# A change to a kernel

A Trainium2 kernel in raw Bass. Each change is traced through the code before it is run; then its result is given, and at the end why.

## The inputs

From the reference program:

~~~python
kernel_name = 'mk_perceiver_d4_seqx_r4_8d9d63'
~~~

The reference program's inputs, by name, type and shape:

~~~text
x: float32 [16, 64, 256]
ctx_1024: float32 [16, 1601, 256]
mask_Bx1x1xS2_fk0: float32 [16, 1, 1, 1601]
mask_BxS2_ik0: int32 [16, 1601]
L0_xattn_Wq: float32 [256, 256]
L0_xattn_bq: float32 [256]
L0_xattn_Wk: float32 [256, 256]
L0_xattn_bk: float32 [256]
L0_xattn_Wv: float32 [256, 256]
L0_xattn_bv: float32 [256]
L0_xattn_Wo: float32 [256, 256]
L0_xattn_bo: float32 [256]
L0_attn_qkv_w: float32 [768, 256]
L0_attn_proj_w: float32 [256, 256]
L0_attn_proj_b: float32 [256]
L0_attn_slopes: float32 [16]
L0_ffn_gate_w: float32 [64, 256]
L0_ffn_gate_bias: float32 [64]
L0_ffn_Wg: float32 [64, 176, 256]
L0_ffn_Wu: float32 [64, 176, 256]
L0_ffn_Wd: float32 [64, 256, 176]
L0_ffn_Sg: float32 [352, 256]
L0_ffn_Su: float32 [352, 256]
L0_ffn_Sd: float32 [256, 352]
L1_xattn_Wq: float32 [256, 256]
L1_xattn_bq: float32 [256]
L1_xattn_Wk: float32 [256, 256]
L1_xattn_bk: float32 [256]
L1_xattn_Wv: float32 [256, 256]
L1_xattn_bv: float32 [256]
L1_xattn_Wo: float32 [256, 256]
L1_xattn_bo: float32 [256]
L1_attn_Wq: float32 [256, 1024]
L1_attn_Wk: float32 [256, 1024]
L1_attn_Wv: float32 [256, 1024]
L1_attn_Wo: float32 [1024, 256]
L1_ffn_fast_b: float32 [16, 16]
L1_ffn_w_fc: float32 [1024, 256]
L1_ffn_w_proj: float32 [256, 1024]
L1_ffn_u: float32 [1024, 16]
L1_ffn_v: float32 [16, 256]
L1_ffn_gate: float32 []
L2_xattn_Wq: float32 [256, 256]
L2_xattn_bq: float32 [256]
L2_xattn_Wk: float32 [256, 256]
L2_xattn_bk: float32 [256]
L2_xattn_Wv: float32 [256, 256]
L2_xattn_bv: float32 [256]
L2_xattn_Wh: float32 [256, 256]
L2_xattn_bh: float32 [256]
L2_attn_lower_bound: float32 [256]
L2_attn_W_in: float32 [256, 768]
L2_attn_b_in: float32 [768]
L2_attn_W_out: float32 [256, 256]
L2_attn_b_out: float32 [256]
L2_attn_gamma: float32 [256]
L2_attn_beta: float32 [256]
L2_ffn_router_w: float32 [256, 14]
L2_ffn_w1: float32 [14, 256, 512]
L2_ffn_b1: float32 [14, 512]
L2_ffn_w2: float32 [14, 512, 256]
L2_ffn_b2: float32 [14, 256]
L3_xattn_Wq: float32 [256, 256]
L3_xattn_bq: float32 [256]
L3_xattn_Wk: float32 [256, 256]
L3_xattn_bk: float32 [256]
L3_xattn_Wv: float32 [256, 256]
L3_xattn_bv: float32 [256]
L3_xattn_Wo: float32 [256, 256]
L3_xattn_bo: float32 [256]
L3_attn_Wq: float32 [256, 256]
L3_attn_bq: float32 [256]
L3_attn_Wk: float32 [256, 256]
L3_attn_bk: float32 [256]
L3_attn_Wv: float32 [256, 256]
L3_attn_bv: float32 [256]
L3_ffn_W1: float32 [1024, 256]
L3_ffn_b1: float32 [1024]
L3_ffn_W2: float32 [256, 1024]
L3_ffn_b2: float32 [256]
L3_ffn_scale: float32 []
~~~

## The kernel

This version passes the check below. Parts that the changes do not touch are left out, as marked.

~~~python
# ... lines 1 to 3 stand in the diff
from concourse import mybir
F32 = mybir.dt.float32
I32 = mybir.dt.int32
F32R = mybir.dt.float32r
ALU = mybir.AluOpType
ACT = mybir.ActivationFunctionType
AX = mybir.AxisListType
P = 128
B, S, D = 16, 64, 256
TOK = B * S
TILES = TOK // P
KC = D // P
HALF = 512
CTX = 1601
HEADS = 16
PAIRS = HEADS // 2
# ... lines 20 to 24 left out
def stage(nc, names):
    sems = [nc.alloc_semaphore(f"{n}_{nc.next_id()}") for n in names.split()]
    with ExitStack() as mem:
        block = mem.enter_context(nc.Block())
        yield (block, *sems)
    nc.clear_and_free_semaphores(sems)
    nc.all_engine_barrier()
def spread(ap, shape):
    return ap.to_broadcast(list(shape))
class Net:
    def __init__(self, nc, dram, ctx):
        self.nc, self.dram = nc, dram
        self.ctx = ctx
        self.x = self.sb("x_tok", [P, TILES, D])
        self.xnT = self.sb("xnT", [P, KC, TOK])
        self.actT = self.sb("actT", [P, KC, TOK])
        self.ident = self.sb("ident", [P, P])
        self.stack2 = self.sb("stack2", [P, S])
        self.ones = self.sb("ones", [P, P])
# ... lines 44 to 49 stand in the diff
    @contextmanager
    def eight_chunks(self, name):
        narrow = self.actT
        with self.nc.sbuf_tensor(name, [P, 8, TOK], F32) as self.actT:
            yield
# ... lines 55 to 60 stand in the diff
    nc, d = net.nc, net.dram
    with stage(nc, "loaded eps_set") as (block, loaded, eps_set):
        @block.sync
        def _(sp):
            sp.dma_start(net.x[:], d["x"].rearrange("(t p) n -> p t n", p=P)).then_inc(loaded, 16)
            sp.dma_start(net.ident[:], d["ident"]).then_inc(loaded, 16)
            sp.dma_start(net.stack2[:], d["stack2"]).then_inc(loaded, 16)
            sp.dma_start(net.parity[:], d["parity"]).then_inc(loaded, 16)
            sp.dma_start(net.swap[:], d["swap16"]).then_inc(loaded, 16)
            sp.wait_ge(loaded, 80)
        @block.vector
        def _(dve):
# ... lines 73 to 79 stand in the diff
        stats = net.sb(tag + "_stats", [P, TILES, 6], ctx=mem)
        mv = net.sb(tag + "_mv", [P, TILES, 2], ctx=mem)
        std = net.sb(tag + "_std", [P, TILES], ctx=mem)
# ... lines 83 to 93 stand in the diff
                nc.vector.bn_stats(stats[:, t, :], src[:, t, :]).then_inc(chain, 1)
            for t in range(TILES):
                dve.wait_ge(chain, t + 1)
                nc.vector.bn_aggr(mv[:, t, :], stats[:, t, :]).then_inc(stats_ready, 1)
            dve.wait_ge(std_ready, 1)
            nc.vector.reciprocal(rstd[:], std[:]).then_inc(chain, 1)
            dve.wait_ge(chain, TILES + 1)
            for t in range(TILES):
                nc.vector.tensor_scalar(xn[:, t, :], src[:, t, :], mv[:, t, 0:1], rstd[:, t:t + 1],
                                        ALU.subtract, ALU.mult).then_inc(xn_ready, 1)
        @block.scalar
# ... lines 105 to 119 stand in the diff
            for t in range(TILES):
                pe.wait_ge(xn_ready, t + 1)
                for c in range(KC):
# ... lines 123 to 218 stand in the diff
    WINDOW = 48
    GROUPS = [(0, 4), (4, 7), (7, 10), (10, 13)]
    KEYS = [(lo * P, min(hi * P, CTX)) for lo, hi in GROUPS]
    CYCLES = 8
    EVEN = CTX + CTX % 2
# ... lines 224 to 226 left out
    names = ("w_in bias_in raw_in0 raw_in1 w_high w_low high_done low_done pad_set mask_in0 mask_in1 side_set shift_set "
             "sums_set q_staged m_full max_done z_step z_ready z_turned nm_ready s_full exp_done k_full k_taken v_full "
             "v_taken pv_full o_taken den_full inverted out_ready")
    with ExitStack() as mem, stage(nc, names) as (
# ... lines 231 to 233 left out
        raw_in, mask_in = (raw_in0, raw_in1), (mask_in0, mask_in1)
        wh = net.sb(tag + "_wh", [P, 2, KC, D], F32R, ctx=mem)
        wl = net.sb(tag + "_wl", [P, 2, KC, D], F32R, ctx=mem)
        col = net.sb(tag + "_bk", [P, KC], ctx=mem)
# ... lines 238 to 240 left out
        kT = net.sb(tag + "_kT", [P, KC, CTX], ctx=mem)
# ... lines 242 to 263 left out
        def inside(b):
            return 0 <= b < B
# ... lines 266 to 293 left out
        def _(sp):
# ... lines 295 to 298 left out
            def load_masks(b, u):
                rows = m_rows[bass.ds(b, 1)].rearrange("o r n -> r (o n)")
                for j in range(4):
                    sp.dma_start(side[32 * j:32 * j + 2, u, 0:CTX].bitcast(F32), rows).then_inc(mask_in[u], 16)
            load_context(0, 0)
            load_context(0, 1)
            sp.dma_start(col[:], d[bk]).then_inc(bias_in, 16)
            sp.dma_start(bvb[:], spread(d[bv], (P, D))).then_inc(bias_in, 16)
            if masked:
                sp.wait_ge(side_set, 1)
                load_masks(0, 0)
                load_masks(1, 1)
# ... lines 311 to 316 stand in the diff
                    load_context(b + 2, k)
                if masked:
                    sp.wait_ge(s_full, CYCLES * b + CYCLES)
                    load_masks(b + 2, b % 2)
        @block.gpsimd
        def _(pool):
            def split_low(b, u, k):
                pool.wait_ge(high_done, 2 * b + k + 1)
                nc.gpsimd.tensor_tensor(cl[:, u, k, 0:CTX], staged(b, k), ch[:, u, k, 0:CTX], ALU.subtract).then_inc(low_done, 1)
            for k in range(KC):
                split_low(0, 0, k)
            if masked:
# ... lines 329 to 337 left out
        def _(pe):
# ... lines 339 to 415 left out
            def attend(u, c, e, bank):
# ... lines 417 to 425 left out
            def cycle(b, u, c, g):
                k = CYCLES * b + 4 * c + g
                half = 2 * b + c
                mine, other = sets[g % 2], sets[1 - g % 2]
# ... lines 430 to 434 left out
                if inside(mb):
                    wait_free(*before(b, c, g))
                    maxima(mb, mu, mc, mg, other)
                pb, pu = (b, u) if c else (b - 1, 1 - u)
                first = 0
                if g == 0 and inside(pb):
                    pe.wait_ge(exp_done, 4 * k + 1 if inside(b) else 4 * B * CYCLES)
                    if c == 1:
                        pe.wait_ge(v_taken, VALUES * pb + VALUES)
                    attend(pu, 1 - c, 0, mine[0])
                    first = 1
                if inside(b + 1):
# ... lines 447 to 452 stand in the diff
                    pe.wait_ge(z_ready, half + 2)
                    nc.tensor.transpose(mine[3][:, 0:P], z[:].rearrange("p j r -> p (j r)").bitcast(F32),
                                        net.ident[:]).then_inc(z_turned, 1)
                if g == 1 and c == 0 and inside(b - 1):
                    if inside(b):
                        pe.wait_ge(exp_done, 4 * k + 4)
                    pe.wait_ge(o_taken, 4 * half)
                    nc.tensor.matmul(mine[3][:, 0:KC * S], net.swap[:], den[:].rearrange("p c s -> p (c s)"), start=True,
                                     stop=True).then_inc(den_full, 1)
                piece = value_piece(b, u, c, g)
                if piece and inside(piece[0]):
# ... lines 464 to 471 stand in the diff
                        cycle(b, u, c, g)
            pe.wait_ge(w_low, 1)
            pe.wait_ge(pad_set, 2)
            pe.wait_ge(shift_set, 2 + masked)
# ... lines 476 to 478 left out
        def _(dve):
            def take_max(b, u, c, g, src, cycle_no):
                unit = cycle_no + 5
                lo, hi = KEYS[g]
                dve.wait_ge(m_full, unit + 1)
                nc.vector.tensor_reduce(pm[:, c, :, g], src[:, :, 0:hi - lo], AX.X, ALU.max).then_inc(max_done, 1)
                if g < 3:
                    return
                half = 2 * b + c
# ... lines 488 to 493 left out
            def take_output(half, c, bank, divided):
                dve.wait_ge(pv_full, half + 1)
                after(dve, out_ready, divided, B)
                for e in range(2):
                    src = bank[:, e * S:(e + 1) * S]
# ... lines 499 to 526 left out
            def one(b, u):
                for c in range(KC):
                    for g in range(4):
                        k = CYCLES * b + 4 * c + g
                        half = 2 * b + c
                        mine = sets[g % 2]
                        mb, mu, mc, mg = max_unit(b, u, c, g)
                        if inside(mb):
                            take_max(mb, mu, mc, mg, net.quads[1 - g % 2], k)
                        pb = b if c else b - 1
                        if g == 1 and c == 0 and inside(b - 1):
# ... lines 538 to 547 stand in the diff
            nc.vector.memset(z[:].bitcast(F32), 0.0).then_inc(shift_set, 1)
            if masked:
                dve.wait_ge(shift_set, 2)
                nc.vector.memset(z[:, :, 0:2].bitcast(F32), 1.0).then_inc(shift_set, 1)
            nc.vector.memset(ch[:, :, :, CTX:EVEN].bitcast(F32), 0.0).then_inc(pad_set, 1)
            nc.vector.memset(cl[:, :, :, CTX:EVEN].bitcast(F32), 0.0).then_inc(pad_set, 1)
            dve.wait_ge(w_high, 1)
            nc.vector.tensor_tensor(wl[:], raw_w, wh[:], ALU.subtract).then_inc(w_low, 1)
# ... lines 556 to 561 left out
        def _(act):
            def one(b, u):
                for c in range(KC):
                    for g in range(4):
                        k = CYCLES * b + 4 * c + g
                        half = 2 * b + c
                        mine = sets[g % 2]
# ... lines 569 to 574 left out
                        if inside(b + 1):
                            lo, hi = KEYS[g]
                            act.wait_ge(k_full, k + 9)
                            nc.scalar.activation(kT[:, c, lo:hi], mine[1 if g == 0 and inside(b if c else b - 1) else 0][:, 0:hi - lo],
                                                 ACT.Identity, bias=col[:, c:c + 1]).then_inc(k_taken, 1)
                        if g == 3 and inside(b + c):
                            act.wait_ge(z_turned, half + 2)
                            nc.scalar.activation(nm[:, 1 - c], mine[3][:, 0:P], ACT.Copy).then_inc(nm_ready, 1)
                        if g == 2 and inside(b + 2):
                            split_high(b + 2, u, c)
            def split_high(b, u, k):
                act.wait_ge(raw_in[k], 16 * b + 16)
                nc.scalar.activation(ch[:, u, k, 0:CTX], staged(b, k), ACT.Copy).then_inc(high_done, 1)
            act.wait_ge(w_in, 32)
            nc.scalar.activation(wh[:], raw_w, ACT.Copy).then_inc(w_high, 1)
            for k in range(KC):
# ... lines 591 to 603 stand in the diff
    with ExitStack() as mem, stage(nc, "wq_in wk_in tab_in full taken rotated") as (
            block, wq_in, wk_in, tab_in, full, taken, rotated):
        w = net.sb(tag + "_w", [P, 4, KC, chunks * P], ctx=mem)
        tabs = net.sb(tag + "_rope", [P, 2, S], ctx=mem)
        part = net.sb(tag + "_part", [P, 2, 2, HALF], ctx=mem)
        @block.sync
        def _(sp):
            for n in range(4):
                sp.dma_start(w[:, n], d[wts[n]].rearrange("(c p) n -> p c n", p=P)).then_inc((wq_in, wk_in)[n // 2], 16)
            sp.dma_start(tabs[:], d[tag + "_rope"]).then_inc(tab_in, 16)
# ... lines 614 to 626 left out
        def _(dve):
            dve.wait_ge(tab_in, 16)
            for n, (t, c, h) in enumerate(UNITS):
                dve.wait_ge(full, n + 1)
                if n >= 2:
                    dve.wait_ge(rotated, n - 1)
                for r in range(2):
                    nc.vector.tensor_tensor(part[:, n % 2, r].rearrange("p (b s) -> p b s", s=S),
                                            net.bank(2 * (n % 4) + r).rearrange("p (b s) -> p b s", s=S),
                                            spread(tabs[:, r:r + 1], (P, B // 2, S)), ALU.mult).then_inc(taken, 1)
        @block.gpsimd
        def _(pool):
            for n, (t, c, h) in enumerate(UNITS):
# ... lines 640 to 646 stand in the diff
    names = ("w_in tab_in xb_ready kb_ready q_ready s_full biased maxed soft p_ready turned pt_ready v_full v_ready "
             "o_full o_ready added inverted summed act_done zeroed bias_ready")
    with ExitStack() as mem, stage(nc, names) as (
            block, w_in, tab_in, xb_ready, kb_ready, q_ready, s_full, biased, maxed, soft, p_ready, turned, pt_ready,
            v_full, v_ready, o_full, o_ready, added, inverted, summed, act_done, zeroed, bias_ready):
        w = net.sb(tag + "_wv", [P, KC, F], ctx=mem)
        xb = net.sb(tag + "_xb", [P, 2, KC, 2, S], ctx=mem)
        qb = net.sb(tag + "_qb", [P, 2, chunks, 2, S], ctx=mem)
        kb = net.sb(tag + "_kb", [P, 2, chunks, S], ctx=mem)
        v2 = net.sb(tag + "_v", [P, 2, F], ctx=mem)
        bias = net.sb(tag + "_bias", [P, PAIRS, S], ctx=mem)
# ... lines 658 to 661 left out
        sums = net.sb(tag + "_sum", [P, PAIRS], ctx=mem)
# ... lines 663 to 670 left out
        def inside(b):
            return not isinstance(b, int) or 0 <= b < B
        def steps(eng, step):
            step(0, 0)
            with eng.Fori(0, (B - 4) // 2) as i:
                for u in range(2):
                    step(2 * i + 1 + u, (1 + u) % 2)
            for b in range(B - 3, B):
                step(b, b % 2)
        @block.sync
        def _(sp):
            sp.dma_start(w[:], d[wv].rearrange("(c p) n -> p c n", p=P)).then_inc(w_in, 16)
            sp.dma_start(dist[:], d[tag + "_dist"]).then_inc(tab_in, 16)
# ... lines 684 to 689 stand in the diff
            with pool.Fori(0, B // 2) as i:
                for u in range(2):
                    b = 2 * i + u
                    pool.wait_ge(s_full, 1 + b)
                    nc.gpsimd.tensor_copy(kb[:, u], kT[:, :, bass.ds(b * S, S)]).then_inc(kb_ready, 1)
                    pool.wait_ge(v_full, 1 + b)
                    for c in range(2):
                        nc.gpsimd.tensor_copy(xb[:, u, :, c, :], net.xnT[:, :, bass.ds(b * S, S)]).then_inc(xb_ready, 1)
        @block.tensor
        def _(pe):
            def scores(b, u):
                pe.wait_ge(q_ready, 2 * b + 2)
                pe.wait_ge(kb_ready, b + 1)
                pe.wait_ge(biased, 2 * b + 2)
                for hp in range(PAIRS):
                    c, r = hp * width // P, hp * width % P
                    dst = s_ps[:, hp * S:(hp + 1) * S] if width == P else net.bank(r // width)[:, c * S:(c + 1) * S]
# ... lines 707 to 803 left out
        def _(act):
            def queries(b, u):
                act.wait_ge(s_full, b + 1)
                for e in range(2):
                    at = 2 * (width // P) + e
                    nc.scalar.activation(qb[:, u, :, e, :], qT[:, :, bass.ds(b * S, S)], ACT.Copy,
                                         scale=net.parity[:, at:at + 1]).then_inc(q_ready, 1)
# ... lines 811 to 836 left out
def causal_attention(net, tag):
    nc, d = net.nc, net.dram
    names = "w_in xb_ready qk_full qk_ready v_full v_ready s_full chain p_ready turned pt_ready o_full added"
    with ExitStack() as mem, stage(nc, names) as (
            block, w_in, xb_ready, qk_full, qk_ready, v_full, v_ready, s_full, chain, p_ready, turned, pt_ready,
            o_full, added):
        w = net.sb(tag + "_w", [P, 3, KC, D], ctx=mem)
        cols = net.sb(tag + "_cols", [P, 2, KC], ctx=mem)
        bvb = net.sb(tag + "_bv", [P, D], ctx=mem)
        mask = net.sb(tag + "_mask", [P, P], ctx=mem)
# ... lines 847 to 854 left out
        def _(sp):
            for n, name in enumerate(("L3_attn_Wq", "L3_attn_Wk", "L3_attn_Wv")):
                sp.dma_start(w[:, n], d[name].rearrange("(c p) n -> p c n", p=P)).then_inc(w_in, 16)
            sp.dma_start(cols[:, 0], d["L3_attn_bq"]).then_inc(w_in, 16)
            sp.dma_start(cols[:, 1], d["L3_attn_bk"]).then_inc(w_in, 16)
            sp.dma_start(bvb[:], spread(d["L3_attn_bv"], (P, D))).then_inc(w_in, 16)
            sp.dma_start(mask[:], d["causal"]).then_inc(w_in, 16)
        @block.gpsimd
        def _(pool):
            with pool.Fori(0, TILES) as t:
                pool.wait_ge(v_full, t + 1)
                nc.gpsimd.tensor_copy(xb[:], net.xnT[:, :, bass.ds(t * P, P)]).then_inc(xb_ready, 1)
# ... lines 867 to 936 left out
def route_groups(net, tag, rwT):
    nc, d = net.nc, net.dram
    E, G, K = 64, 8, 8
# ... lines 940 to 942 left out
        gb = net.sb(tag + "_gb", [P, E], ctx=mem)
# ... lines 944 to 955 left out
        def _(sp):
            sp.dma_start(w[:], d["gate_wT"].rearrange("(c p) n -> p c n", p=P)).then_inc(w_in, 16)
            sp.dma_start(gb[:], spread(d["gate_bias"], (P, E))).then_inc(w_in, 16)
            sp.dma_start(tri[:], spread(d["tri8"].unsqueeze(0), (P, G, G))).then_inc(w_in, 16)
# ... lines 960 to 973 left out
        def _(act):
            act.wait_ge(logits, 1)
            nc.scalar.activation(score[:].rearrange("p t e -> p (t e)"), net.bank(0), ACT.Sigmoid).then_inc(sig, 1)
# ... lines 977 to 1017 left out
def route_top1(net, tag, rwT):
    nc, d = net.nc, net.dram
    E = 14
# ... lines 1021 to 1031 left out
        def _(sp):
            sp.dma_start(w[:], d["router_w"].rearrange("(c p) n -> p c n", p=P)).then_inc(w_in, 16)
            sp.dma_start(tri[:], spread(d["tri14"].unsqueeze(0), (P, E, E))).then_inc(w_in, 16)
# ... lines 1035 to 1048 left out
        def _(act):
            act.wait_ge(shifted, 1)
            nc.scalar.activation(pr[:], pr[:], ACT.Exp).then_inc(ex, 1)
# ... lines 1052 to 1090 left out
        w_in = (w_in0, w_in1)
        w = net.sb(tag + "_w", [P, 2, WIDTH], ctx=mem)
# ... lines 1093 to 1259 left out
        def _(sp):
            sp.dma_start(w[:], d[name].rearrange("(t p) n -> p t n", p=P)).then_inc(w_in, 16)
# ... lines 1262 to 1294 left out
        def _(act):
            for c in range(cols // P):
                for h in range(0, tiles, 4):
                    n = c * -(-tiles // 4) + h // 4
                    z = min(h + 4, tiles)
                    act.wait_ge(turned, n + 1)
                    nc.scalar.activation(out[:, c, h * P:z * P], net.bank(n % 8)[:, 0:(z - h) * P], ACT.Copy).then_inc(taken, 1)
def bit_hidden(net, tag, wfcT):
    nc, d = net.nc, net.dram
    R = 16
# ... lines 1305 to 1314 left out
        def _(sp):
            sp.dma_start(vT[:], d["L1_ffn_vT"].rearrange("(c p) n -> p c n", p=P)).then_inc(w_in, 16)
            sp.dma_start(fbT[:], d["L1_ffn_fbT"]).then_inc(w_in, 16)
            sp.dma_start(uT[:], d["L1_ffn_uT"]).then_inc(w_in, 16)
            sp.dma_start(gate[:], spread(d["L1_ffn_gate"], (R, 1))).then_inc(w_in, 16)
# ... lines 1320 to 1338 left out
        def _(act):
            for n in range(16):
                act.wait_ge(made, n + 1)
                if n >= 2:
                    act.wait_ge(squared, n - 1)
                nc.scalar.activation(r[:, n % 2], net.bank(n % 8), ACT.Relu).then_inc(relu_done, 1)
# ... lines 1345 to 1358 left out
def scan_mixer(net, tag, y):
    nc, d = net.nc, net.dram
    names = "w_in made taken chain pchain u_ready p_ready out_ready turned y_taken"
    with ExitStack() as mem, stage(nc, names) as (
            block, w_in, made, taken, chain, pchain, u_ready, p_ready, out_ready, turned, y_taken):
        w = net.sb(tag + "_w", [P, KC, 6 * P], ctx=mem)
        bcols = net.sb(tag + "_b", [P, 6], ctx=mem)
# ... lines 1366 to 1379 left out
        def _(sp):
            sp.dma_start(w[:], d["L2_attn_W_in"].rearrange("(c p) n -> p c n", p=P)).then_inc(w_in, 16)
            sp.dma_start(bcols[:], d["L2_attn_b_in"]).then_inc(w_in, 16)
            sp.dma_start(lb[:], d["L2_attn_lb"]).then_inc(w_in, 16)
# ... lines 1384 to 1401 left out
        def _(act):
            act.wait_ge(w_in, 48)
            for n in range(12):
                c, tok = n // 2, slice((n % 2) * HALF, (n % 2 + 1) * HALF)
                act.wait_ge(made, n + 1)
                nc.scalar.activation(net.actT[:, c, tok], net.bank(n % 8), ACT.Silu if c < 2 else ACT.Sigmoid,
                                     bias=bcols[:, c:c + 1]).then_inc(taken, 1)
# ... lines 1409 to 1458 left out
def lora_hidden(net, tag, gm, e2):
    nc, d = net.nc, net.dram
    names = "w_in chain picked ev_made ev_taken e_ready c_made c_taken made taken g_made g_taken"
    R = 64
    with ExitStack() as mem, stage(nc, names) as (
            block, w_in, chain, picked, ev_made, ev_taken, e_ready, c_made, c_taken, made, taken, g_made, g_taken):
        w = net.sb(tag + "_w", [P, KC, 1024], ctx=mem)
        b1 = net.sb(tag + "_b1", [P, 8], ctx=mem)
        scale = net.sb(tag + "_scale", [R, 1], ctx=mem)
# ... lines 1468 to 1475 left out
        def _(sp):
            sp.dma_start(w[:], d["L3_ffn_W1T"].rearrange("(c p) n -> p c n", p=P)).then_inc(w_in, 16)
            sp.dma_start(b1[:], d["L3_ffn_b1"]).then_inc(w_in, 16)
            sp.dma_start(scale[:], spread(d["L3_ffn_scale"], (R, 1))).then_inc(w_in, 16)
            sp.dma_start(own[:], d["own_batch"]).then_inc(w_in, 16)
            sp.dma_start(m4[:], d["m4"]).then_inc(w_in, 16)
# ... lines 1482 to 1510 left out
        def _(act):
            act.wait_ge(w_in, 80)
            for n in range(16):
                act.wait_ge(made, n + 1)
                nc.scalar.activation(net.actT[:, n // 2, (n % 2) * HALF:(n % 2 + 1) * HALF], net.bank(n % 8), ACT.Gelu,
                                     bias=b1[:, n // 2:n // 2 + 1]).then_inc(taken, 1)
        @block.vector
        def _(dve):
            for n, first in enumerate(FIRST):
                for c in range(KC):
                    src = net.xnT[:, c].rearrange("p (b s) -> p b s", s=S)[:, :, first:first + 7:2]
# ... lines 1522 to 1541 left out
def heads_reshaped(net, tag, scratch):
    nc, d = net.nc, net.dram
    names = "turned taken stored loaded turned_back taken_back"
    with ExitStack() as mem, stage(nc, names) as (block, turned, taken, stored, loaded, turned_back, taken_back):
# ... lines 1546 to 1548 left out
        def _(sp):
            for t in range(TILES):
                sp.wait_ge(taken, t + 1)
                for e in range(2):
                    sp.dma_start(scratch[2 * t + e].rearrange("h s f -> s h f"),
                                 a[e * S:(e + 1) * S, t, :].rearrange("p (h f) -> p h f", f=16)).then_inc(stored, 16)
            sp.wait_ge(stored, 32 * TILES)
            flat = scratch.rearrange("b h s f -> (b h s f)").rearrange("(t p n) -> p t n", p=P, n=D)
            sp.dma_start(r[:], flat).then_inc(loaded, 16)
# ... lines 1558 to 1571 left out
        def _(act):
            for t in range(TILES):
                act.wait_ge(turned, t + 1)
                nc.scalar.activation(a[:, t, :], net.bank(t)[:, 0:D], ACT.Copy).then_inc(taken, 1)
            for t in range(TILES):
                act.wait_ge(turned_back, t + 1)
                nc.scalar.activation(net.actT[:, 0:KC, t * P:(t + 1) * P],
                                     net.bank(t)[:, 0:D].rearrange("p (c n) -> p c n", c=KC), ACT.Copy).then_inc(taken_back, 1)
def program(nc, dram, out, only=None):
    with ExitStack() as ctx:
        net = Net(nc, dram, ctx)
# ... lines 1583 to 1642 stand in the diff
def _columns(v, chunks):
    return np.ascontiguousarray(v.reshape(chunks, P).T)
def _rope(head_dim, sections):
    inv = (1.0 / 10000.0 ** (np.arange(0, head_dim, 2, dtype=np.float32) / np.float32(head_dim))).astype(np.float32)
# ... lines 1647 to 1655 left out
def arrange(a):
# ... lines 1657 to 1670 left out
    for l, wo, bo in ((0, "Wo", "bo"), (1, "Wo", "bo"), (2, "Wh", "bh"), (3, "Wo", "bo")):
        pre = f"L{l}_xattn_"
# ... lines 1673 to 1743 left out
def kernel(**inputs):
# ... lines 1745 to 1747 left out
    arrays, dram = {}, {}
    for name, v in arrange({k: np.asarray(v) for k, v in inputs.items()}).items():
        arrays["in_" + name] = v
        dram[name] = nc.dram_tensor("in_" + name, v.shape, mybir.dt.from_np(v.dtype), kind="ExternalInput").ap()
# ... lines 1752 to 1755 left out
~~~

## The check

Each version is built for the chip and then run in the instruction-level simulator with its race detector on. The run must end, and the outputs must be finite and agree with the reference within bounds. A version can fail by a data race, a semaphore race, a deadlock, NaN or inf, wrong values, a read of memory that it has not written, or a refusal by the build. The simulator fills memory that was never written with NaN and refuses most reads of bytes that still belong to an earlier tile. The race detector takes semaphore waits and drains, with what follows from them, as order. Queue order serves between TensorE's matmuls and transposes, except in the row-tile case below; on another engine it does not order a compute instruction's write after an earlier compute instruction's read, whatever the distance. It also counts as data races, when nothing orders them, two engines on one PSUM bank and 32-partition quadrant, reads included; two matmuls from different row tiles of one tiling mode into one bank and quadrant; and two Pool instructions in which different Q7 cores both read or both write the same 16 partitions, the cores being counted from each operand's start partition. A wait on an engine's compute instruction covers its earlier compute instructions. Most reads of SBUF or PSUM bytes last written under another tensor's name are refused, padding included.

## Change 1, to the kernel above

~~~diff
--- before.py
+++ after.py
@@ -1,3 +1,4 @@
+from collections import namedtuple
 from contextlib import ExitStack, contextmanager
 import numpy as np
 import concourse.bass as bass
@@ -44,6 +45,11 @@
         self.parity = self.sb("parity", [P, 14])
         self.eps = self.sb("eps", [P, 1])
         self.swap = self.sb("swap", [P, P])
+        self.qT = self.sb("qT", [P, KC, TOK])
+        self.next_w = self.sb("next_w", [P, KC, D])
+        self.next_b = self.sb("next_b", [P, D])
+        self.next_in = nc.alloc_semaphore("next_in")
+        self.next_count = 0
         whole = [ctx.enter_context(nc.psum_tensor(f"banks{i}", [P, 2048], F32)) for i in range(2)]
         self.quads = [q[:].rearrange("p (j n) -> p j n", j=4) for q in whole]
         self.ps = [whole[i // 2][:, (i % 2) * 1024:(i % 2) * 1024 + 1024] for i in range(4)]
@@ -55,6 +61,12 @@
         self.actT = narrow
     def sb(self, name, shape, dt=F32, ctx=None):
         return (ctx or self.ctx).enter_context(self.nc.sbuf_tensor(name, shape, dt))
+    def load_next(self, sp, w, bias, into=None):
+        sp.dma_start((into or self.next_w)[:], self.dram[w].rearrange("(c p) n -> p c n", p=P)).then_inc(self.next_in, 16)
+        self.next_count += 16
+        if bias:
+            sp.dma_start(self.next_b[:], spread(self.dram[bias], (P, D))).then_inc(self.next_in, 16)
+            self.next_count += 16
     def bank(self, i):
         return self.ps[i // 2][:, (i % 2) * 512:(i % 2) * 512 + 512]
 def load_all(net):
@@ -73,7 +85,7 @@
             nc.vector.memset(net.eps[:], EPS).then_inc(eps_set, 1)
             nc.vector.memset(net.ones[:], 1.0).then_inc(eps_set, 1)
             dve.wait_ge(eps_set, 2)
-def norm(net, tag, src, gamma=None, beta=None):
+def norm(net, tag, src, gamma, beta, ahead):
     nc, d = net.nc, net.dram
     with ExitStack() as mem, stage(nc, "chain stats_ready std_ready xn_ready turned taken cols") as (
             block, chain, stats_ready, std_ready, xn_ready, turned, taken, cols):
@@ -83,11 +95,11 @@
         rstd = net.sb(tag + "_rstd", [P, TILES], ctx=mem)
         xn = net.sb(tag + "_xn", [P, TILES, D], ctx=mem)
         gb = net.sb(tag + "_gb", [P, 2 * KC], ctx=mem)
-        if gamma:
-            @block.sync
-            def _(sp):
-                sp.dma_start(gb[:, 0:KC], d[gamma]).then_inc(cols, 16)
-                sp.dma_start(gb[:, KC:2 * KC], d[beta]).then_inc(cols, 16)
+        @block.sync
+        def _(sp):
+            sp.dma_start(gb[:, 0:KC], d[gamma]).then_inc(cols, 16)
+            sp.dma_start(gb[:, KC:2 * KC], d[beta]).then_inc(cols, 16)
+            net.load_next(sp, *ahead)
         @block.vector
         def _(dve):
             for t in range(TILES):
@@ -105,15 +117,12 @@
         def _(act):
             act.wait_ge(stats_ready, TILES)
             nc.scalar.activation(std[:], mv[:, :, 1], ACT.Sqrt, bias=net.eps[:, 0:1]).then_inc(std_ready, 1)
-            if gamma:
-                act.wait_ge(cols, 32)
+            act.wait_ge(cols, 32)
             for t in range(TILES):
                 act.wait_ge(turned, t + 1)
                 for c in range(KC):
-                    kw = dict(scale=gb[:, c:c + 1], bias=gb[:, KC + c:KC + c + 1]) if gamma else {}
-                    fn = ACT.Identity if gamma else ACT.Copy
-                    last = nc.scalar.activation(net.xnT[:, c, t * P:(t + 1) * P],
-                                                net.bank(t % 8)[:, c * P:(c + 1) * P], fn, **kw)
+                    last = nc.scalar.activation(net.xnT[:, c, t * P:(t + 1) * P], net.bank(t % 8)[:, c * P:(c + 1) * P],
+                                                ACT.Identity, scale=gb[:, c:c + 1], bias=gb[:, KC + c:KC + c + 1])
                 last.then_inc(taken, 1)
         @block.tensor
         def _(pe):
@@ -123,96 +132,180 @@
                     last = nc.tensor.transpose(net.bank(t % 8)[:, c * P:(c + 1) * P],
                                                xn[:, t, c * P:(c + 1) * P], net.ident[:])
                 last.then_inc(turned, 1)
-def project(net, tag, w, bias, chunks=KC, extra=None, src=None, w_sb=None, out=None):
+def project(net, tag, w, bias, chunks, extra, out):
     nc, d = net.nc, net.dram
-    src = src or net.actT
-    with ExitStack() as mem, stage(nc, "w_in made added stored") as (block, w_in, made, added, stored):
-        wsb = w_sb or net.sb(tag + "_w", [P, chunks, D], ctx=mem)
-        brow = net.sb(tag + "_b", [1, D], ctx=mem)
+    src = net.actT
+    with ExitStack() as mem, stage(nc, "w_in b_in made biased added stored") as (
+            block, w_in, b_in, made, biased, added, stored):
+        wsb = net.sb(tag + "_w", [P, chunks, D], ctx=mem)
+        bsb = net.sb(tag + "_b", [P, D], ctx=mem)
         @block.sync
         def _(sp):
-            if not w_sb:
-                sp.dma_start(wsb[:], d[w].rearrange("(c p) n -> p c n", p=P)).then_inc(w_in, 16)
-            if bias:
-                sp.dma_start(brow[:], d[bias]).then_inc(w_in, 16)
-            if out is not None:
-                for t in range(TILES):
-                    sp.wait_ge(added, t + 1)
-                    sp.dma_start(out[t * P:(t + 1) * P, :], net.x[:, t, :]).then_inc(stored, 16)
-                sp.wait_ge(stored, 16 * TILES)
+            sp.dma_start(bsb[:], spread(d[bias], (P, D))).then_inc(b_in, 16)
+            sp.dma_start(wsb[:], d[w].rearrange("(c p) n -> p c n", p=P)).then_inc(w_in, 16)
+            for t in range(TILES):
+                sp.wait_ge(added, t + 1)
+                sp.dma_start(out[t * P:(t + 1) * P, :], net.x[:, t, :]).then_inc(stored, 16)
+            sp.wait_ge(stored, 16 * TILES)
+        @block.gpsimd
+        def _(pool):
+            pool.wait_ge(b_in, 16)
+            for t in range(TILES):
+                nc.gpsimd.tensor_tensor(net.x[:, t, :], net.x[:, t, :], bsb[:], ALU.add).then_inc(biased, 1)
         @block.tensor
         def _(pe):
-            if bias or not w_sb:
-                pe.wait_ge(w_in, 16 * (bool(bias) + (not w_sb)))
-            for t in range(TILES):
-                dst = net.bank(t % 8)[:, 0:D]
-                if bias:
-                    nc.tensor.matmul(dst, net.ones[0:1, :], brow[:], start=True, stop=False)
-                for k, (a, b) in enumerate(extra(t) if extra else []):
-                    nc.tensor.matmul(dst, a, b, start=(k == 0 and not bias), stop=False)
+            pe.wait_ge(w_in, 16)
+            for t in range(TILES):
+                dst = net.bank(t)[:, 0:D]
+                for k, (a, b) in enumerate(extra(t)):
+                    nc.tensor.matmul(dst, a, b, start=(k == 0), stop=False)
                 for c in range(chunks):
-                    last = nc.tensor.matmul(dst, src[:, c, t * P:(t + 1) * P], wsb[:, c, :],
-                                            start=(c == 0 and not bias and not extra), stop=(c == chunks - 1))
+                    last = nc.tensor.matmul(dst, src[:, c, t * P:(t + 1) * P], wsb[:, c, :], start=False, stop=(c == chunks - 1))
                 last.then_inc(made, 1)
         @block.vector
         def _(dve):
             for t in range(TILES):
                 dve.wait_ge(made, t + 1)
-                nc.vector.tensor_tensor(net.x[:, t, :], net.x[:, t, :], net.bank(t % 8)[:, 0:D],
-                                        ALU.add).then_inc(added, 1)
-def queries(net, tag, wq, bq, mask, qT, m_rows):
+                dve.wait_ge(biased, t + 1)
+                nc.vector.tensor_tensor(net.x[:, t, :], net.x[:, t, :], net.bank(t)[:, 0:D], ALU.add).then_inc(added, 1)
+Add = namedtuple("Add", "w bias chunks src w_sb ahead", defaults=(KC, None, None, True))
+Query = namedtuple("Query", "w bias mask m_rows")
+def refresh(net, tag, add=None, query=None):
     nc, d = net.nc, net.dram
-    with ExitStack() as mem, stage(nc, "w_in m_in full bias_scaled q_ready m_full m_high m_low stored") as (
-            block, w_in, m_in, full, bias_scaled, q_ready, m_full, m_high, m_low, stored):
-        w = net.sb(tag + "_wq", [P, KC, D], ctx=mem)
-        col = net.sb(tag + "_bq", [P, KC], ctx=mem)
-        scaled = net.sb(tag + "_bqs", [P, 1], ctx=mem)
-        m = net.sb(tag + "_mf", [B, CTX], ctx=mem) if mask else None
-        m_parts = net.sb(tag + "_mhl", [B, 2, CTX], F32R, ctx=mem) if mask else None
-        @block.sync
-        def _(sp):
-            sp.dma_start(w[:], d[wq].rearrange("(c p) n -> p c n", p=P)).then_inc(w_in, 16)
-            sp.dma_start(col[:], d[bq]).then_inc(w_in, 16)
-            if mask:
-                sp.dma_start(m[:].bitcast(I32) if mask == "mask_int" else m[:], d[mask]).then_inc(m_in, 16)
-                sp.wait_ge(m_high, 1)
-                sp.wait_ge(m_low, 1)
-                sp.dma_start(m_rows, m_parts[:].bitcast(F32)).then_inc(stored, 16)
-                sp.wait_ge(stored, 16)
+    names = ("made biased added stats_ready var_ready std_ready rstd_ready xn_ready turned taken wq_in mask_in q_full "
+             "bias_scaled q_ready m_full m_high m_low stored")
+    with ExitStack() as mem, stage(nc, names) as (
+            block, made, biased, added, stats_ready, var_ready, std_ready, rstd_ready, xn_ready, turned, taken, wq_in,
+            mask_in, q_full, bias_scaled, q_ready, m_full, m_high, m_low, stored):
+        if add:
+            src = add.src or net.actT
+            w = add.w_sb or net.next_w
+        stats = net.sb(tag + "_stats", [P, TILES, 6], ctx=mem)
+        mv = net.sb(tag + "_mv", [P, TILES, 2], ctx=mem)
+        std = net.sb(tag + "_std", [P, TILES], ctx=mem)
+        rstd = net.sb(tag + "_rstd", [P, TILES], ctx=mem)
+        xn = net.sb(tag + "_xn", [P, TILES, D], ctx=mem)
+        warm = net.sb(tag + "_warm", [P, 1], ctx=mem)
+        mask = query.mask if query else None
+        if query:
+            wq = net.sb(tag + "_wq", [P, KC, D], ctx=mem)
+            col = net.sb(tag + "_bq", [P, KC], ctx=mem)
+            scaled = net.sb(tag + "_bqs", [P, 1], ctx=mem)
+            m = net.sb(tag + "_mf", [B, CTX], ctx=mem) if mask else None
+            m_parts = net.sb(tag + "_mhl", [B, 2, CTX], F32R, ctx=mem) if mask else None
+        sums = [net.bank(t // 2)[:, (t % 2) * D:(t % 2) * D + D] for t in range(TILES)]
+        turns = [net.bank(4 + t // 2)[:, (t % 2) * D:(t % 2) * D + D] for t in range(TILES)]
+        LEAD = 3
+        MASK_AT = 1
+        if query:
+            @block.sync
+            def _(sp):
+                sp.dma_start(wq[:], d[query.w].rearrange("(c p) n -> p c n", p=P)).then_inc(wq_in, 16)
+                sp.dma_start(col[:], d[query.bias]).then_inc(wq_in, 16)
+                if mask:
+                    sp.dma_start(m[:].bitcast(I32) if mask == "mask_int" else m[:], d[mask]).then_inc(mask_in, 16)
+                    sp.wait_ge(m_high, 1)
+                    sp.wait_ge(m_low, 1)
+                    sp.dma_start(query.m_rows, m_parts[:].bitcast(F32)).then_inc(stored, 16)
+                    sp.wait_ge(stored, 16)
+        if add and add.bias:
+            @block.gpsimd
+            def _(pool):
+                pool.wait_ge(net.next_in, net.next_count)
+                for t in range(TILES):
+                    nc.gpsimd.tensor_tensor(net.x[:, t, :], net.x[:, t, :], net.next_b[:], ALU.add).then_inc(biased, 1)
         @block.tensor
         def _(pe):
-            pe.wait_ge(w_in, 32)
-            for c in range(KC):
+            def turn(t):
+                pe.wait_ge(xn_ready, t + 1)
+                for c in range(KC):
+                    last = nc.tensor.transpose(turns[t][:, c * P:(c + 1) * P], xn[:, t, c * P:(c + 1) * P], net.ident[:])
+                last.then_inc(turned, 1)
+            if add and add.ahead:
+                pe.wait_ge(net.next_in, net.next_count)
+            for t in range(TILES + LEAD):
+                if add and t < TILES:
+                    for c in range(add.chunks):
+                        last = nc.tensor.matmul(sums[t], src[:, c, t * P:(t + 1) * P], w[:, c, :],
+                                                start=(c == 0), stop=(c == add.chunks - 1))
+                    last.then_inc(made, 1)
+                if t >= LEAD:
+                    turn(t - LEAD)
+            if query:
+                pe.wait_ge(wq_in, 32)
                 for h in range(2):
-                    for k in range(KC):
-                        last = nc.tensor.matmul(net.bank(2 * c + h), w[:, k, c * P:(c + 1) * P],
-                                                net.xnT[:, k, h * HALF:(h + 1) * HALF], start=(k == 0), stop=(k == KC - 1))
-                last.then_inc(full, 1)
+                    pe.wait_ge(taken, 4 * h + 4)
+                    if add:
+                        pe.wait_ge(added, 4 * h + 4)
+                    for c in range(KC):
+                        for k in range(KC):
+                            last = nc.tensor.matmul(net.bank(2 * h + c), wq[:, k, c * P:(c + 1) * P],
+                                                    net.xnT[:, k, h * HALF:(h + 1) * HALF], start=(k == 0), stop=(k == KC - 1))
+                        last.then_inc(q_full, 1)
         @block.vector
         def _(dve):
-            if mask:
-                dve.wait_ge(m_in, 16)
-                if mask == "mask_f32":
-                    nc.vector.tensor_scalar(m[:], m[:], -1e9, None, ALU.mult).then_inc(m_full, 1)
-                else:
-                    nc.vector.tensor_scalar(m[:], m[:].bitcast(I32), 0.0, -3e38, ALU.is_equal, ALU.mult).then_inc(m_full, 1)
-            dve.wait_ge(w_in, 32)
-            nc.vector.tensor_scalar(scaled[:], col[:, 1:2], 0.25, None, ALU.mult).then_inc(bias_scaled, 1)
-            dve.wait_ge(full, 1)
-            nc.vector.tensor_scalar(qT[:, 0], net.ps[0], col[:, 0:1], 0.25, ALU.add, ALU.mult).then_inc(q_ready, 1)
-            if mask:
-                dve.wait_ge(m_high, 1)
-                nc.vector.tensor_tensor(m_parts[:, 1], m[:], m_parts[:, 0], ALU.subtract).then_inc(m_low, 1)
-            dve.wait_ge(q_ready, 2)
+            for t in range(TILES + 1):
+                if add and t < TILES:
+                    dve.wait_ge(made, t + 1)
+                    if add.bias:
+                        dve.wait_ge(biased, t + 1)
+                    nc.vector.tensor_tensor(net.x[:, t, :], net.x[:, t, :], sums[t], ALU.add).then_inc(added, 1)
+                if t:
+                    dve.wait_ge(std_ready, t)
+                    nc.vector.reciprocal(rstd[:, t - 1:t], std[:, t - 1:t]).then_inc(rstd_ready, 1)
+                if t < TILES:
+                    if add:
+                        dve.wait_ge(added, t + 1)
+                    nc.vector.bn_stats(stats[:, t, :], net.x[:, t, :]).then_inc(stats_ready, 1)
+                if t:
+                    dve.wait_ge(rstd_ready, t)
+                    nc.vector.tensor_scalar(xn[:, t - 1, :], net.x[:, t - 1, :], mv[:, t - 1, 0:1], rstd[:, t - 1:t],
+                                            ALU.subtract, ALU.mult).then_inc(xn_ready, 1)
+                if t < TILES:
+                    dve.wait_ge(stats_ready, t + 1)
+                    nc.vector.bn_aggr(mv[:, t, :], stats[:, t, :]).then_inc(var_ready, 1)
+                if mask and t == MASK_AT:
+                    dve.wait_ge(mask_in, 16)
+                    if mask == "mask_f32":
+                        nc.vector.tensor_scalar(m[:], m[:], -1e9, None, ALU.mult).then_inc(m_full, 1)
+                    else:
+                        nc.vector.tensor_scalar(m[:], m[:].bitcast(I32), 0.0, -3e38, ALU.is_equal, ALU.mult).then_inc(m_full, 1)
+            if query:
+                dve.wait_ge(wq_in, 32)
+                nc.vector.tensor_scalar(scaled[:], col[:, 1:2], 0.25, None, ALU.mult).then_inc(bias_scaled, 1)
+                if mask:
+                    dve.wait_ge(m_high, 1)
+                    nc.vector.tensor_tensor(m_parts[:, 1], m[:], m_parts[:, 0], ALU.subtract).then_inc(m_low, 1)
+                for h in range(2):
+                    dve.wait_ge(q_full, 2 * h + 1)
+                    nc.vector.tensor_scalar(net.qT[:, 0, h * HALF:(h + 1) * HALF], net.bank(2 * h), col[:, 0:1], 0.25,
+                                            ALU.add, ALU.mult).then_inc(q_ready, 1)
+                dve.wait_ge(q_ready, 4)
         @block.scalar
         def _(act):
-            if mask:
-                act.wait_ge(m_full, 1)
-                nc.scalar.activation(m_parts[:, 0], m[:], ACT.Copy).then_inc(m_high, 1)
-            act.wait_ge(bias_scaled, 1)
-            act.wait_ge(full, 2)
-            nc.scalar.activation(qT[:, 1], net.ps[1], ACT.Identity, scale=0.25, bias=scaled[:, 0:1]).then_inc(q_ready, 1)
-def cross_attention(net, tag, wk, bk, wv, bv, qT, m_rows):
+            def deviation(t):
+                act.wait_ge(var_ready, t + 1)
+                nc.scalar.activation(std[:, t:t + 1], mv[:, t, 1:2], ACT.Sqrt, bias=net.eps[:, 0:1]).then_inc(std_ready, 1)
+            def take(t):
+                act.wait_ge(turned, t + 1)
+                nc.scalar.activation(net.xnT[:, :, t * P:(t + 1) * P], turns[t].rearrange("p (c n) -> p c n", c=KC),
+                                     ACT.Copy).then_inc(taken, 1)
+            nc.scalar.activation(warm[:], net.eps[:, 0:1], ACT.Sqrt)
+            for t in range(TILES + LEAD):
+                if t >= LEAD:
+                    take(t - LEAD)
+                if t < TILES:
+                    deviation(t)
+                if mask and t == MASK_AT + LEAD:
+                    act.wait_ge(m_full, 1)
+                    nc.scalar.activation(m_parts[:, 0], m[:], ACT.Copy).then_inc(m_high, 1)
+            if query:
+                act.wait_ge(bias_scaled, 1)
+                for h in range(2):
+                    act.wait_ge(q_full, 2 * h + 2)
+                    nc.scalar.activation(net.qT[:, 1, h * HALF:(h + 1) * HALF], net.bank(2 * h + 1), ACT.Identity,
+                                         scale=0.25, bias=scaled[:, 0:1]).then_inc(q_ready, 1)
+def cross_attention(net, tag, wk, bk, wv, bv, qT, m_rows, ahead):
     nc, d = net.nc, net.dram
     masked = m_rows is not None
     PADDED = KEY_TILES * P
@@ -311,6 +404,7 @@
             for k in range(KC):
                 sp.wait_ge(low_done, k + 1)
                 load_context(1, k)
+            net.load_next(sp, *ahead)
             for b in range(B - 2):
                 for k in range(KC):
                     sp.wait_ge(low_done, 2 * b + k + 4)
@@ -447,6 +541,8 @@
                     if inside(b):
                         pe.wait_ge(exp_done, 4 * k + 1 + first)
                     project_k(b + 1, 1 - u, c, g, mine[first])
+                if first:
+                    attend(pu, 1 - c, 1, mine[0])
                 if g == 3 and inside(b + c):
                     if inside(b):
                         pe.wait_ge(exp_done, 4 * k + 4)
@@ -464,8 +560,6 @@
                     if inside(b):
                         pe.wait_ge(exp_done, 4 * k + 2 + first)
                     project_v(*piece[1:], mine[1 + first])
-                if first:
-                    attend(pu, 1 - c, 1, mine[0])
             def one(b, u):
                 for c in range(KC):
                     for g in range(4):
@@ -538,10 +632,10 @@
                             divide(b - 1, mine[3])
                         piece = value_piece(b, u, c, g)
                         present = piece and inside(piece[0])
+                        if g == 0 and inside(pb):
+                            take_output(half - 1, 1 - c, mine[0], pb)
                         if present:
                             take_v(*piece, mine[2 if g == 0 and inside(pb) else 1])
-                        if g == 0 and inside(pb):
-                            take_output(half - 1, 1 - c, mine[0], pb)
                         if g == 0 and c == 0 and inside(b - 1) and inside(b + 1):
                             take_q(b + 1, 1 - u)
             nc.vector.tensor_copy(ones_r[:], net.ones[:]).then_inc(shift_set, 1)
@@ -591,13 +685,13 @@
                 split_high(0, 0, k)
             act.wait_ge(bias_in, 32)
             each_batch(one)
-def self_attention(net, tag, width, chunks, wts, extra_bias):
+def self_attention(net, tag, width, chunks, wts, extra_bias, ahead):
     with ExitStack() as mem:
         F = chunks * P
         qT = net.sb(tag + "_qT", [P, chunks, TOK], ctx=mem)
         kT = net.sb(tag + "_kT", [P, chunks, TOK], ctx=mem)
         rotary(net, tag, chunks, wts, (qT, kT))
-        attend_batches(net, tag, width, chunks, wts[4], extra_bias, qT, kT)
+        attend_batches(net, tag, width, chunks, wts[4], extra_bias, qT, kT, ahead)
 def rotary(net, tag, chunks, wts, outs):
     nc, d = net.nc, net.dram
     UNITS = [(t, c, h) for t in range(2) for c in range(chunks) for h in range(2)]
@@ -640,7 +734,7 @@
                 pool.wait_ge(taken, 2 * n + 2)
                 nc.gpsimd.tensor_tensor(outs[t][:, c, h * HALF:(h + 1) * HALF], part[:, n % 2, 0], part[:, n % 2, 1],
                                         ALU.add).then_inc(rotated, 1)
-def attend_batches(net, tag, width, chunks, wv, extra_bias, qT, kT):
+def attend_batches(net, tag, width, chunks, wv, extra_bias, qT, kT, ahead):
     nc, d = net.nc, net.dram
     F = chunks * P
     N = chunks * S
@@ -684,6 +778,7 @@
             if extra_bias == "alibi":
                 for e in range(2):
                     sp.dma_start(slopes[e * S:(e + 1) * S, :], spread(d["slopes"][e:e + 1], (S, PAIRS))).then_inc(tab_in, 16)
+            net.load_next(sp, *ahead)
         @block.gpsimd
         def _(pool):
             nc.gpsimd.memset(o_bd[:], 0.0).then_inc(zeroed, 1)
@@ -1583,60 +1678,62 @@
         scratch = nc.dram_tensor("heads_scratch", (B, HEADS, S, 16), F32, kind="Internal").ap()
         m_rows = nc.dram_tensor("mask_rows", (B, 2, CTX), F32, kind="Internal").ap()
         load_all(net)
-        def xattn(layer, wo, bo, mask=None, scratch=None):
+        def query(layer, mask=None):
             pre = f"L{layer}_xattn_"
-            norm(net, f"nx{layer}", net.x)
-            with net.nc.sbuf_tensor(f"qT{layer}", [P, KC, TOK], F32) as qT:
-                queries(net, f"q{layer}", pre + "Wq", pre + "bq", mask, qT, m_rows)
-                cross_attention(net, f"x{layer}", pre + "Wk", pre + "bk", pre + "Wv", pre + "bv", qT,
-                                m_rows if mask else None)
-            if scratch is not None:
-                heads_reshaped(net, f"xr{layer}", scratch)
-            project(net, f"px{layer}", pre + wo, pre + bo)
-        xattn(0, "Wo", "bo")
-        norm(net, "na0", net.x)
-        self_attention(net, "a0", 32, 2, ["L0_q", "L0_qr", "L0_k", "L0_kr", "L0_v"], "alibi")
-        project(net, "pa0", "L0_proj", "L0_proj_b")
-        norm(net, "nf0", net.x)
+            return Query(pre + "Wq", pre + "bq", mask, m_rows)
+        def xattn(layer, wo, bo, masked):
+            pre = f"L{layer}_xattn_"
+            cross_attention(net, f"x{layer}", pre + "Wk", pre + "bk", pre + "Wv", pre + "bv", net.qT,
+                            m_rows if masked else None, (pre + wo, pre + bo))
+            return Add(pre + wo, pre + bo)
+        refresh(net, "nx0", query=query(0))
+        out_of_cross = xattn(0, "Wo", "bo", False)
+        refresh(net, "na0", add=out_of_cross)
+        self_attention(net, "a0", 32, 2, ["L0_q", "L0_qr", "L0_k", "L0_kr", "L0_v"], "alibi", ("L0_proj", "L0_proj_b"))
+        refresh(net, "nf0", add=Add("L0_proj", "L0_proj_b"))
         with ExitStack() as mem:
             rwT = net.sb("rw0", [P, TOK], ctx=mem)
             route_groups(net, "r0", rwT)
             experts(net, "e0", "L0_pack", L0_TILES, P, rwT, "L0_b2", True)
-        xattn(1, "Wo", "bo", "mask_f32")
-        norm(net, "na1", net.x)
-        with net.eight_chunks("act_a1"):
-            self_attention(net, "a1", 128, 8, ["L1_q", "L1_qr", "L1_k", "L1_kr", "L1_v"], "band")
-            project(net, "pa1", "L1_attn_Wo", None, chunks=8)
-        norm(net, "nf1", net.x)
+        refresh(net, "nx1", query=query(1, "mask_f32"))
+        out_of_cross = xattn(1, "Wo", "bo", True)
+        refresh(net, "na1", add=out_of_cross)
+        with net.eight_chunks("act_a1"), ExitStack() as mem:
+            wo = net.sb("pa1_w", [P, 8, D], ctx=mem)
+            self_attention(net, "a1", 128, 8, ["L1_q", "L1_qr", "L1_k", "L1_kr", "L1_v"], "band", ("L1_attn_Wo", None, wo))
+            refresh(net, "nf1", add=Add("L1_attn_Wo", None, 8, None, wo))
         with net.eight_chunks("act_f1"), ExitStack() as mem:
             wfcT = net.sb("wfcT", [P, KC, 1024], ctx=mem)
             wprT = net.sb("wprT", [P, 8, D], ctx=mem)
             ternary(net, "tf", "L1_ffn_w_fc", 8, 256, wfcT)
             ternary(net, "tp", "L1_ffn_w_proj", 2, 1024, wprT)
             bit_hidden(net, "bh", wfcT)
-            project(net, "pf1", None, None, chunks=8, w_sb=wprT)
-        xattn(2, "Wh", "bh", scratch=scratch)
-        norm(net, "na2", net.x)
+            refresh(net, "nx2", add=Add(None, None, 8, None, wprT, False), query=query(2))
+        out_of_cross = xattn(2, "Wh", "bh", False)
+        heads_reshaped(net, "xr2", scratch)
+        refresh(net, "na2", add=out_of_cross)
         with net.eight_chunks("act_mix"), ExitStack() as mem:
             y = net.sb("mix_y", [P, TILES, D], ctx=mem)
             scan_mixer(net, "sm", y)
-            norm(net, "ny2", y, "L2_attn_gamma", "L2_attn_beta")
-        project(net, "pa2", "L2_attn_W_out", "L2_attn_b_out", src=net.xnT)
-        norm(net, "nf2", net.x)
+            norm(net, "ny2", y, "L2_attn_gamma", "L2_attn_beta", ("L2_attn_W_out", "L2_attn_b_out"))
+        refresh(net, "nf2", add=Add("L2_attn_W_out", "L2_attn_b_out", KC, net.xnT))
         with ExitStack() as mem:
             rwT = net.sb("rw2", [P, TOK], ctx=mem)
             route_top1(net, "r2", rwT)
             experts(net, "e2", "L2_pack", L2_TILES, P, rwT, "L2_ffn_b2", False)
-        xattn(3, "Wo", "bo", "mask_int")
-        norm(net, "na3", net.x)
+        refresh(net, "nx3", query=query(3, "mask_int"))
+        out_of_cross = xattn(3, "Wo", "bo", True)
+        refresh(net, "na3", add=out_of_cross)
         causal_attention(net, "a3")
-        norm(net, "nf3", net.x)
+        refresh(net, "nf3")
         with net.eight_chunks("act_f3"), ExitStack() as mem:
             gm = net.sb("gm", [64, 4, TOK], ctx=mem)
             e2 = net.sb("e2f", [64, 4, D], ctx=mem)
             lora_hidden(net, "lh", gm, e2)
-            project(net, "pf3", "L3_ffn_W2T", "L3_ffn_b2", chunks=8, out=out,
-                    extra=lambda t: [(gm[:, r, t * P:(t + 1) * P], e2[:, r, :]) for r in range(4)])
+            project(net, "pf3", "L3_ffn_W2T", "L3_ffn_b2", 8,
+                    lambda t: [(gm[:, r, t * P:(t + 1) * P], e2[:, r, :]) for r in range(4)], out)
+        nc.clear_and_free_semaphores([net.next_in])
+        nc.all_engine_barrier()
 L0_ROWS = 64 * 176 + 352
 L0_TILES = 2 * -(-L0_ROWS // (2 * P))
 L2_TILES = 14 * 4
~~~

### Trace

1. The hunks in order.
 - Net: persistent `qT`, `next_w`, `next_b`, semaphore `next_in`, Python counter `next_count`; `load_next` DMAs.
 - `norm`: gamma always present, and `load_next` on sync.
 - `project`: bias now added by Pool, banks 0 to 7.
 - `refresh`: new stage fusing residual add, norm and queries; `sums` in banks 0 to 3, `turns` in banks 4 to 7, `LEAD = 3`.
 - `cross_attention`: `load_next`; the second `attend` moves before the `g == 3` transpose and the `project_v` step; `take_output` moves before `take_v`.
 - `self_attention`, `attend_batches`: `ahead` passed through to `load_next`.
 - `program`: the sequence rewritten; `next_in` cleared at the end.

2. `next_in` counts. Can a wait be met by the wrong increments? Cross-attention 0 issues two DMAs, so `next_count` is 32 when `refresh("na0")` is traced, and both Pool and PE wait for 32, the full sum. The next pair, issued in `attend_batches`, gives 64 for `nf0`. With `("L1_attn_Wo", None, wo)` only 16 is added, and PE waits for the new total. `nx2` has `ahead` False and `wprT` as weights, so it needs no DMA wait. Every wait asks for all increments issued so far. The last load, in cross-attention 3, is waited for in `na3`, and stage barriers separate that from the final clear. This closes.

3. `next_w` reuse. Could a new load overwrite weights still being read? Each load sits in a stage after the refresh that read the previous contents, and `nc.all_engine_barrier()` ends every stage. `wo` for a1 comes from an `ExitStack` that outlives both stages. Closed.

4. Space at a1. Persistent: x 8, xnT 8, actT 8, qT 8, next_w 2, next_b 1, small ones about 2 KiB, near 37. Add act_a1 32, wo 8, qT and kT 64, rotary w 32, part 8 and tabs 0.5: about 181.5 KiB against roughly 208 usable. In `attend_batches` some buffers are left out, so that total cannot be formed; the printed ones reach about 173.

5. `refresh` vector chain, t = 0, 1, 8. At t = 0: add waits `made` 1, `bn_stats` waits `added` 1, `bn_aggr` waits `stats_ready` 1. At t = 1: `reciprocal` of column 0 waits `std_ready` 1, `tensor_scalar` waits `rstd_ready` 1. Its read of `mv[:, 0]` follows, since `std_ready` 1 came from ACT after `var_ready` 1. At t = 8 only the normalisation of tile 7 remains. Could it deadlock? ACT at t = 3 does `take(0)` before `deviation(3)`; `take(0)` needs `turned` 1, which PE gives at its t = 3 after `xn_ready` 1 and the matmuls of tiles 0 to 3. Those matmuls need nothing from DVE. The cycle does not close, so there is no deadlock.

6. `nf2` reads `net.xnT` as `src` while `take(t)` writes it. Does the write of tile t race with the matmul read of tile t? `turned` t+1 is incremented by `turn(t)`, which stands in PE order three trips after the matmuls of t, and a wait on it covers the earlier PE work. Ordered.

7. Banks of `turns`, in the first call `nx0`. `turns = [net.bank(4 + t // 2)[:, (t % 2) * D:...]`: tile 0 is bank 4 columns 0 to 255, tile 1 is bank 4 columns 256 to 511. A bank is 512 fp32, 2 KiB, so tiles 0 and 1 share one bank in all four quadrants. PE at t = 3 runs `turn(0)` and raises `turned` to 1. ACT then runs `take(0)`, reading bank 4. PE at t = 4 runs `turn(1)` after only `pe.wait_ge(xn_ready, t + 1)`, that is `xn_ready` 2, and writes bank 4. Does that wait imply `take(0)` done? `xn_ready` 2 comes from DVE after `rstd_ready` 2, from `std_ready` 2, from ACT's `deviation(1)`. ACT's order is deviation 0, 1, 2, then `take(0)`, then `deviation(3)`. So `deviation(1)` stands before `take(0)` and says nothing about it. PE waits on `taken` only in the query part, after all turns. The read and the write of bank 4 are unordered.

8. A middle pair: tiles 2 and 3 share bank 5. `take(2)` is in ACT's trip 5; `turn(3)` needs `xn_ready` 4, thus `deviation(3)`, in ACT's trip 3. Unordered again. Tiles 6 and 7: `turn(7)` needs `deviation(7)`, in ACT's trip 7, while `take(6)` is in trip 9. Unordered.

9. Banks of `sums`, in `na0`. Tiles 0 and 1 share bank 0. PE computes tile 0, raises `made` to 1, and goes straight to tile 1 with no wait between. DVE waits `made` 1 (and `biased` 1) and reads `sums[0]` from bank 0 while PE writes columns 256 to 511 there. Nothing orders them. The Trainium skill's page "PSUM — Partial Sum Buffer" states that TensorE writing and another engine reading one bank and quadrant collide even at disjoint columns, with no arbitration by the hardware. The old `norm` used `net.bank(t % 8)`, one full bank per tile, so its reads and later writes never met.

10. Query matmuls: for h = 0 banks 0 and 1 need `added` 4, for h = 1 banks 2 and 3 need `added` 8. Those are covered. DVE reads banks 0 and 2, ACT reads 1 and 3, after `q_full` 1 to 4, so each bank is finished.

11. `cross_attention` reorder: PE issues both `attend` halves into `mine[0]` before `project_v`, and DVE takes the output before `take_v`, matching the PE order. The bodies of `attend` and `wait_free` are left out, so no finding rests on this.

12. Weighing. Counts, values and space show no fault in the printed lines. The half-bank packing leaves PE writes unordered against ACT reads in the very first `refresh`, and against DVE reads from `na0` on. Missing order exists on every schedule and is met before any output comparison. The forecast is a PSUM bank conflict reported as a data race.

Verdict before the run: it fails with a data race (chance of passing: 4 in 100).

### Result

The version failed with a data race.

~~~text
PsumBankConflict: PSUM bank conflict (core 0): Activation READ(banks1) and the earlier PE WRITE(banks1) both use PSUM bank 4, partitions 0-31, and nothing orders them: the earlier instruction is PE instruction #4 and engine Activation is only synchronized with PE instructions through #2.
Prior Instruction I-122 :  PE Matmult out=[dt.float32@banks1_set+384:[[2048, 128], [1, 128]]] in=[dt.float32@ident_set:[[128, 128], [1, 128]], dt.float32@nx0_xn_set+384:[[2048, 128], [1, 128]]] start_tensor_calc=True stop_tensor_calc=True is_transpose=True tile_size=(128, 128) tile_position=(0, 0)  update:S[turned_99]++1
Current Instruction I-227 : ACT Activation wait:S[turned_99]>=1 out=[dt.float32@xnT_set:[[2048, 128], [1024, 2], [1, 128]]] in=[dt.float32@banks1_set:[[2048, 128], [1, 256]], 0, 1, 0] func=ActivationFunctionType.Copy  update:S[taken_100]++1
~~~

## Trying a fix

Steps 7 and 8 found this fault: ACT instruction I-227, `take(0)`, reads all of bank 4 after `turned` 1, while PE's I-122 writes `banks1` from +384, the second half of tile 1. The same half-bank pairing in `sums`, found in step 9, is mended too.

~~~diff
--- before.py
+++ after.py
@@ -194,6 +194,6 @@
             m = net.sb(tag + "_mf", [B, CTX], ctx=mem) if mask else None
             m_parts = net.sb(tag + "_mhl", [B, 2, CTX], F32R, ctx=mem) if mask else None
-        sums = [net.bank(t // 2)[:, (t % 2) * D:(t % 2) * D + D] for t in range(TILES)]
-        turns = [net.bank(4 + t // 2)[:, (t % 2) * D:(t % 2) * D + D] for t in range(TILES)]
+        sums = [net.bank(t % 4)[:, (t // 4) * D:(t // 4) * D + D] for t in range(TILES)]
+        turns = [net.bank(4 + t % 4)[:, (t // 4) * D:(t // 4) * D + D] for t in range(TILES)]
         LEAD = 3
         MASK_AT = 1
~~~

Bank mates are now t and t + 4. `turn(t + 4)` waits for `xn_ready` t + 5, hence `deviation(t + 4)`, which follows `take(t)` on ACT. The matmuls of t + 4 follow `turn(t)`, whose `xn_ready` t + 1 comes after DVE's add of tile t. Before the query matmuls, `turn(7)` has already implied all eight adds. Waits, counts and space stay unchanged, so no deadlock is added. The left-out `attend` lines could still hide a second fault. Chance of passing: 88 in 100.

The patched version passed the check.

The pass confirms that the new pairing closes both conflicts in the simulator; the patched version was not run on a chip. It cures the fault, adds no wait, and gives up no overlap. Its order rests on `LEAD = 3`: a larger lead would leave `sums` unordered. One correction: I-227 does not read "all of bank 4"; its input `[1, 256]` is 256 of the bank's 512 columns.

## Why change 1 failed

The check's text decides it: two engines on one PSUM bank and 32-partition quadrant need an order, reads included. The Trainium skill's PSUM page adds that disjoint columns still collide. The old `norm` was safe through `net.bank(t % 8)`. A chip would be harmed whenever the accesses overlap: by that page, the collision raises an error and readers mostly get wrong data.

The trace in hindsight. Step 7 decided it, naming the very stage, bank and pair. The second fault, in step 9, is not named by the message, since `nx0` has no add; it follows from the code, and the patched version lacks it. The pass settles, for the simulator, the doubts on `next_in`, space, deadlock and the moved `attend`, all of which that version keeps. Step 4's sum for `attend_batches` and step 11 rested on left-out lines and said so.

To carry over. When a change packs two tiles into one PSUM bank and 32-partition quadrant, check that each engine's accesses there are ordered against every other engine's, reads included, whatever the columns. When the mapping changes again, recount which tile last used each bank that later code waits for, and which existing waits already give that order.
